# A change to a kernel

A Trainium2 kernel in raw Bass. Each change is traced through the code before it is run; then its result is given, and at the end why.

## The inputs

From the reference program:

~~~python
kernel_name = 'mk_xattn_seq_d4_seqx_r4_3fb1d8'
~~~

The reference program's inputs, by name, type and shape:

~~~text
x: float32 [16, 100, 512]
ctx_2048: float32 [16, 361, 512]
mask_Bx1xSxS2_ff0: float32 [16, 1, 100, 361]
mask_BxS2_bf1: bool [16, 361]
L0_xattn_Wq: float32 [512, 512]
L0_xattn_bq: float32 [512]
L0_xattn_Wk: float32 [512, 128]
L0_xattn_bk: float32 [128]
L0_xattn_Wv: float32 [512, 128]
L0_xattn_bv: float32 [128]
L0_xattn_Wo: float32 [512, 512]
L0_xattn_bo: float32 [512]
L0_xattn_gamma: float32 [512]
L0_xattn_beta: float32 [512]
L1_xattn_ln1_w: float32 [512]
L1_xattn_ln1_b: float32 [512]
L1_xattn_ln2_w: float32 [512]
L1_xattn_ln2_b: float32 [512]
L1_xattn_maa_x: float32 [512]
L1_xattn_maa_w1: float32 [512, 160]
L1_xattn_maa_w2: float32 [5, 32, 512]
L1_xattn_maa_stack: float32 [1, 5, 512]
L1_xattn_time_decay: float32 [512]
L1_xattn_td_w1: float32 [512, 64]
L1_xattn_td_w2: float32 [64, 512]
L1_xattn_u: float32 [32, 16, 1]
L1_xattn_Wr: float32 [512, 512]
L1_xattn_Wk: float32 [512, 512]
L1_xattn_Wv: float32 [512, 512]
L1_xattn_Wg: float32 [512, 512]
L1_xattn_Wo: float32 [512, 512]
L1_xattn_gn_w: float32 [512]
L1_xattn_gn_b: float32 [512]
L1_xattn_ffn_maa_k: float32 [512]
L1_xattn_ffn_maa_r: float32 [512]
L1_xattn_Wfk: float32 [512, 512]
L1_xattn_Wfr: float32 [512, 512]
L1_xattn_Wfv: float32 [512, 512]
L2_xattn_ln1_w: float32 [512]
L2_xattn_ln1_b: float32 [512]
L2_xattn_q_w: float32 [512, 512]
L2_xattn_q_b: float32 [512]
L2_xattn_k_w: float32 [512, 512]
L2_xattn_k_b: float32 [512]
L2_xattn_v_w: float32 [512, 512]
L2_xattn_v_b: float32 [512]
L2_xattn_cproj_w: float32 [512, 512]
L2_xattn_cproj_b: float32 [512]
L2_xattn_ln2_w: float32 [512]
L2_xattn_ln2_b: float32 [512]
L2_xattn_fc_w: float32 [512, 2048]
L2_xattn_fc_b: float32 [2048]
L2_xattn_proj_w: float32 [2048, 512]
L2_xattn_proj_b: float32 [512]
L3_xattn_ln1_w: float32 [512]
L3_xattn_ln1_b: float32 [512]
L3_xattn_ln2_w: float32 [512]
L3_xattn_ln2_b: float32 [512]
L3_xattn_maa_x: float32 [512]
L3_xattn_maa_w1: float32 [512, 160]
L3_xattn_maa_w2: float32 [5, 32, 512]
L3_xattn_maa_stack: float32 [1, 5, 512]
L3_xattn_time_decay: float32 [512]
L3_xattn_td_w1: float32 [512, 64]
L3_xattn_td_w2: float32 [64, 512]
L3_xattn_u: float32 [32, 16, 1]
L3_xattn_Wr: float32 [512, 512]
L3_xattn_Wk: float32 [512, 512]
L3_xattn_Wv: float32 [512, 512]
L3_xattn_Wg: float32 [512, 512]
L3_xattn_Wo: float32 [512, 512]
L3_xattn_gn_w: float32 [512]
L3_xattn_gn_b: float32 [512]
L3_xattn_ffn_maa_k: float32 [512]
L3_xattn_ffn_maa_r: float32 [512]
L3_xattn_Wfk: float32 [512, 512]
L3_xattn_Wfr: float32 [512, 512]
L3_xattn_Wfv: float32 [512, 512]
~~~

## The kernel

This version passes the check below. Parts that the changes do not touch are left out, as marked.

~~~python
from contextlib import ExitStack
import numpy as np
import concourse.bass as bass
from concourse import mybir
F32 = mybir.dt.float32
F32R = mybir.dt.float32r
MASK = mybir.dt.from_np(np.dtype(bool))
ALU = mybir.AluOpType
ACT = mybir.ActivationFunctionType
B, L, S, D = 16, 100, 361, 512
P = 128
C = D // P
T = B * L
NB = 2
N = NB * L
G = B // NB
# ... lines 17 to 19 left out
DM, DD = 32, 64
F = 2048
SC = [(0, 128), (128, 128), (256, S - 256)]
FLT = float(np.finfo(np.float32).max)
ARENA = 53200
# ... lines 25 to 27 left out
        self.sem, self.per = sem, per
    def at(self, i, n=0):
        return i * self.per + n + 1
def ds(i, n):
    return bass.ds(i * n, n)
class Region:
    def __init__(self, arena, start):
        self.arena, self.at = arena, start
    def take(self, *shape):
        n = int(np.prod(shape))
        v = self.arena[:, self.at:self.at + n]
# ... lines 39 to 47 left out
class Core:
    def __init__(self, nc, ctx, dram):
        self.nc, self.ctx, self.dram, self.signals = nc, ctx, dram, []
        self.arena = ctx.enter_context(nc.sbuf_tensor("arena", [P, ARENA], F32))
        r = Region(self.arena, 0)
# ... lines 53 to 59 left out
        self.epsc = r.take(2)
        self.st = r.take(C, 2, B)
        self.own = r.at
# ... lines 63 to 69 stand in the diff
    def new_signal(self, name, per=1):
        self.signals.append(Signal(self.ctx.enter_context(self.nc.semaphore(name)), per))
        return self.signals[-1]
    def part(self, w, m, rows=P):
        return self.psum[0:rows, 2 * w + m // 2, (m % 2) * N:(m % 2) * N + N]
    def load(self, sp, quarters):
        x = self.dram["xT"].rearrange("p (c t) -> p c t", c=C)
        for q in quarters:
            tokens = slice(q * 2 * N, (q + 1) * 2 * N)
            told = self.input_rest if q else self.input_head
            sp.dma_start(self.X[:, :, tokens], x[:, :, tokens]).then_inc(told.sem, 16)
            if q == 1:
# ... lines 82 to 87 stand in the diff
                    sp.wait_ge(*after.early)
                    waited = 1
                if b > after.left and waited < 2:
                    sp.wait_ge(*after.done)
                    waited = 2
            sp.dma_start(self.arena[:, a:b], source(a, b)).then_inc(told(n), 16)
        if after and waited < 2:
# ... lines 95 to 103 stand in the diff
        else:
            eng.wait_ge(self.input_head.sem, self.input_head.at(1))
            eng.wait_ge(self.input_rest.sem, self.input_rest.at(1))
            eng.wait_ge(self.constants.sem, self.constants.at(1))
class Layer:
    def __init__(self, sync, tensor, vector, scalar, gpsimd, done, early, left, pieces):
        self.sync, self.tensor, self.vector, self.scalar, self.gpsimd = sync, tensor, vector, scalar, gpsimd
        self.done, self.early, self.left, self.pieces = done, early, left, pieces
def two(v):
    return v.rearrange("p (a b) n -> p a (b n)", a=2)
def program(nc, dram, out_dram, layers=(0, 1, 2, 3)):
    with ExitStack() as ctx:
        core = Core(nc, ctx, dram)
        shared = RwkvMemory(core)
        stack, after = [], None
        for n in layers:
            if n % 2 == 0:
                stack.append((mha_attention if n else gqa_attention)(core, f"L{n}", after))
            else:
                stack.append(rwkv(core, shared, f"L{n}", 0 if n == 1 else G, after))
            after = stack[-1]
        block = ctx.enter_context(nc.Block())
# ... lines 126 to 132 stand in the diff
            x = out_dram.rearrange("p (c t) -> p c t", c=C)
            with sp.Fori(0, n) as g:
                sp.wait_ge(*done(g))
                sp.dma_start(x[:, :, ds(g, T // n)], core.X[:, :, ds(g, T // n)]).then_inc(core.stored.sem, 16)
# ... lines 137 to 142 stand in the diff
        def _(pe):
            for layer in stack:
                layer.tensor(pe)
# ... lines 146 to 153 left out
def norm_signals(core, name, per=2):
    return [core.new_signal(f"{name}_{n}", per) for n in ("mu", "cen", "sq", "var", "lnv", "rstd", "nrm")]
class Norm:
    def __init__(self, core, told, nth, eps, mean_in, var_in):
        self.core, self.nth, self.eps = core, nth + 1, eps
        self.mean_ps, self.var_ps = (core.bank[b][:, 0:N] for b in (mean_in, var_in))
        self.mu, self.cen, self.sq, self.var, self.lnv, self.rstd, self.nrm = told
    def memory(self, r, rs=None):
        self.yc, self.s2 = r.take(C, N), r.take(C, N)
        self.rs = r.take(N) if rs is None else rs
        return self
    def pe_mean(self, pe, src, i):
        for c in range(C):
            mm = pe.matmul(self.mean_ps, self.core.mean_w, src(c), start=c == 0, stop=c == C - 1)
        mm.then_inc(self.mu.sem, 1)
# ... lines 169 to 175 left out
    def pe_var(self, pe, i):
        pe.wait_ge(self.sq.sem, self.sq.at(i, self.nth))
        for c in range(C):
            mm = pe.matmul(self.var_ps, self.core.mean_w, self.s2[:, c, :], start=c == 0,
                           stop=c == C - 1)
        mm.then_inc(self.var.sem, 1)
    def act_rstd(self, act, i):
        act.wait_ge(self.var.sem, self.var.at(i, self.nth))
        act.activation(self.rs, self.var_ps, ACT.Ln,
                       bias=self.core.epsc[:, self.eps:self.eps + 1]).then_inc(self.lnv.sem, 1)
# ... lines 186 to 193 left out
def project(pe, core, w, weight, src, k_chunks=C, m_chunks=range(C)):
    for m in m_chunks:
        for k in range(k_chunks):
            mm = pe.matmul(core.part(w, m), weight[:, k, m * P:(m + 1) * P], src(k), start=k == 0,
                           stop=k == k_chunks - 1)
    return mm
VEC = ["ln1_w", "ln1_b", "maa_x", "stack0", "stack1", "stack2", "stack3", "stack4", "time_decay", "u", "gn_w",
       "gn_b", "ln2_w", "ln2_b", "ffn_maa_k", "ffn_maa_r", "zero"]
RWKV_SIGNALS = dict(
    weights=16 * 5, weights_back=16 * 4, columns=3, v_out=32,
# ... lines 204 to 211 left out
BACK = DM * 2
class RwkvMemory:
    def __init__(self, core):
        r = Region(core.arena, core.own)
        start = r.at
        self.W = {}
        for n in ("r", "k", "v", "g"):
            self.W[n] = r.take(C, D)
        self.w1 = r.take(C, 5 * DM)
        self.w2 = r.take(D)
        self.low = r.take(D)
# ... lines 223 to 226 left out
        for n in ("o", "fr", "fk", "fv"):
            self.W[n] = r.take(C, D)
        self.start, q = start, C * D
# ... lines 230 to 254 left out
def rwkv(core, m, name, base, after):
# ... lines 256 to 259 left out
    def wait(eng, n, i, k=0):
# ... lines 261 to 267 left out
    def pairs(v, cc):
# ... lines 269 to 280 left out
    def sync(sp):
        n = len(m.front_spans)
        core.load_weights(sp, after, m.front_spans + m.back_spans,
                          lambda a, b: dram[name + "_w"][:, a - m.start:b - m.start],
                          lambda k: sem("weights" if k < n else "weights_back"))
# ... lines 286 to 307 left out
    def turns(eng, body):
        core.wait_before(eng, after)
        wait(eng, "weights", occ + 1)
# ... lines 311 to 319 left out
    def tensor(pe):
        def body(i, g, front, rec, back, tail):
            f, b, t = i + 1, i - 1, i - 2
            def reduce(pair, j):
                wait(pe, "r_states", j, 2 * pair + 2)
                for n in (2 * pair, 2 * pair + 1):
                    cc, q, _, t0 = item(n)
                    rv = m.ring[n % 4].rearrange("p (h c) (b e) -> p h (c b) e", h=2, b=NB)
                    for h in range(2):
                        r0 = 32 * (t0 + h)
                        mm = pe.matmul(psum[r0:r0 + 32, 6, 0:2 * N], core.red_w[:, 24 - 8 * q:56 - 8 * q],
                                       rv[:, h, :, 0:L], start=q == 0, stop=q == 3)
                mm.then_inc(sem("r_states_sum"), 1)
            def project_half(n, src, h, bank, told):
                for j in range(2):
                    for k in range(C):
                        c = 2 * h + j
                        mm = pe.matmul(chunk(bank, j), m.W[n][:, k, c * P:(c + 1) * P], src[:, k, :], start=k == 0,
                                       stop=k == C - 1)
                mm.then_inc(sem(told), 1)
            def heads(weight, src, told):
                for c in range(C):
                    mm = pe.matmul(chunk(4 + c // 2, c % 2), weight, src[:, c, :], start=True, stop=True)
                mm.then_inc(sem(told), 1)
            def mix(x):
                w, th, r0 = (m.w2, m.tha, DM * x) if x < 4 else (m.low, m.thl, BACK)
                for c in range(C):
                    mm = pe.matmul(chunk(4 + c // 2, c % 2), w[r0:r0 + DM, c * P:(c + 1) * P], th[r0:r0 + DM, :],
                                   start=True, stop=True)
                mm.then_inc(sem("mix_sum"), 1)
# ... lines 350 to 411 left out
            if front:
# ... lines 413 to 417 left out
                for k in range(C):
                    mm = pe.matmul(chunk(7, 1, BACK, BACK + DM), m.w1[:, k, P:P + DM], m.xx[:, k, :], start=k == 0,
                                   stop=k == C - 1)
                mm.then_inc(sem("mix_hidden_sum"), 1)
# ... lines 422 to 458 left out
            if front:
                wait(pe, "mixed", f, 2)
                for k in range(C):
                    mm = pe.matmul(chunk(3, 0, 0, DD), m.td1[:, k, :], m.xm[1][:, k, :], start=k == 0, stop=k == C - 1)
                mm.then_inc(sem("decay_hidden_sum"), 1)
# ... lines 464 to 471 left out
            if front:
                wait(pe, "decay_hidden", f, 1)
                wait(pe, "mix_term", f, 16)
                for c in range(C):
                    mm = pe.matmul(chunk(4 + c // 2, c % 2), m.low[0:DD, c * P:(c + 1) * P], m.thl[0:DD, :], start=True,
                                   stop=True)
                mm.then_inc(sem("decay_sum"), 1)
# ... lines 479 to 493 left out
    def vector(dve):
# ... lines 495 to 671 left out
        core.wait_before(dve, after)
        wait(dve, "weights", occ + 1)
# ... lines 674 to 677 left out
    def scalar(act):
        def body(i, g, front, rec, back, tail):
# ... lines 680 to 689 left out
            def decay(j, cc):
                for h in range(2):
                    dst = m.we[:, cc, 2 * h:2 * h + 2].rearrange("p c (b e) -> p (c b) e", b=NB)[:, :, 1:E]
                    act.activation(dst, pairs(m.e1, cc), ACT.Exp, scale=-1.0).then_inc(sem("decay"), 1)
# ... lines 694 to 731 left out
            if back:
# ... lines 733 to 735 left out
                act.activation(two(m.ors), wide[2], ACT.Ln, bias=core.epsc[:, 0:1]).then_inc(sem("head_log_var"), 1)
# ... lines 737 to 794 left out
            if back:
# ... lines 796 to 798 left out
                for c in range(C):
                    act.activation(m.xs2[:, c, :, 1:E], seq(m.n2.yc)[:, c], ACT.Identity, bias=vec("ln2_b", c),
# ... lines 801 to 807 left out
            if front:
                wait(act, "decay_sum", f, 1)
                for c in range(C):
                    act.activation(m.e1[:, c, :], chunk(4 + c // 2, c % 2), ACT.Exp, bias=vec("time_decay", c)).then_inc(
# ... lines 812 to 834 left out
    def gpsimd(pool):
        def body(i, g, front, rec, back, tail):
# ... lines 837 to 840 left out
            for n in range(16):
                if rec:
# ... lines 843 to 845 left out
                    rb = pairs(m.r, n // 8).unsqueeze(1).broadcast_to([P, 2, 2 * NB, L])
# ... lines 847 to 863 left out
def gqa_attention(core, name, after):
    X, part, dram, bank, ident = core.X, core.part, core.dram, core.bank, core.ident
    s = lambda n, per=1: core.new_signal(name + "_" + n, per)
    KV, H, TURNS = P, 64, B // 2
    QUADS = H // 4
    scale = -1.0 / np.sqrt(D // 32)
    parity, one, minus_one = core.hmask[:, 0:2], core.hmask[:, 2:3], core.hmask[:, 3:4]
    r = Region(core.arena, core.own)
    start = r.at
    Wq = r.take(C, D)
    Wk = r.take(C, KV)
    Wv = r.take(C, KV)
    ctxt = [r.take(C, S) for _ in range(2)]
    kT = [r.take(S) for _ in range(2)]
    raw = r.take(S)
    nmask = [r.take(S) for _ in range(2)]
# ... lines 880 to 882 left out
    pT = [r.take(3, 4, 4 * L) for _ in range(2)]
    spread_rden = r.take(4 * L)
    nmx, den, rden, carry = (r.take(H) for _ in range(4))
    rden_rows = r.take(4, 4, 2, 16)
    left = r.at
    Wo = r.take(C, D)
    vec = r.take(26, C)
    bv_rows = r.take(KV)
    w_end = r.at
# ... lines 892 to 894 left out
    s2 = [n.s2.rearrange("p c n -> p (c n)") for n in norms]
    sm = [s2[0][:, 0:S], s2[0][:, S:2 * S], s2[1][:, 0:S], s2[1][:, S:2 * S]]
# ... lines 897 to 903 stand in the diff
    mask_in = s("mask", 32)
    mask_ready, q_masked = s("mask_ready", 2), s("qm", 4)
    k_sum, v_sum, k_ready, v_ready = s("k_sum", 2), s("v_sum", 6), s("k_ready", 2), s("v_ready", 8)
# ... lines 907 to 913 stand in the diff
    pairs = G // 2
    def spans(a, b, n):
        step = -(-(b - a) // n)
        return [(a + k * step, min(b, a + (k + 1) * step)) for k in range(n)]
    def turns(eng, step):
        for q in range(QUADS):
            step(0, q, True, False)
        with eng.Fori(1, TURNS - 1) as t:
            for q in range(QUADS):
                step(t, q, False, False)
        for q in range(QUADS + 6):
            step(TURNS - 1, q, False, True)
    def there(q, first):
# ... lines 927 to 933 stand in the diff
            if not first:
                sp.wait_ge(v_sum.sem, v_sum.at(t, 3 * u - 3))
            sp.dma_start(ctxt[u], dram["ctxT"][bass.ds(b, 1)].rearrange("o p c s -> p (o c) s")).then_inc(
# ... lines 937 to 943 left out
        with sp.Fori(1, TURNS) as t:
            for u in range(2):
                loads(t, sp.snap(2 * t + u), u, False)
# ... lines 947 to 953 stand in the diff
                    pe.wait_ge(q_ready.sem, q_ready.at(t, 4 * u - 4))
                src = lambda k: X[:, k, bass.ds(t * (2 * N) + u * N, N)]
                project(pe, core, 2 + u, Wq, src).then_inc(q_sum.sem, 1)
        if not after:
# ... lines 958 to 973 stand in the diff
            a, n = SC[j]
            if j == 0:
                pe.wait_ge(k_ready.sem, k_ready.at(t, u + 1))
                if u or not first:
                    pe.wait_ge(rden_spread.sem, rden_spread.at(t, u))
            for k in range(C):
                mm = pe.matmul(bank[6][0:n, j * P:(j + 1) * P], ctxt[u][:, k, a:a + n], Wv[:, k, :], start=k == 0,
                               stop=k == C - 1)
            mm.then_inc(v_sum.sem, 1)
        def spread_reciprocals(t, u, last):
            pe.wait_ge(rden_repeated.sem, rden_repeated.at(t, 2 * u + 2))
            if not (last and u):
                pe.wait_ge(k_ready.sem, k_ready.at(t, u + 2))
            for g in range(4):
                mm = pe.matmul(bank[6][:, g * L:(g + 1) * L], rden_rows[0:L, g].rearrange("l n o d -> l (n o d)"),
                               ident[0:L, 0:L], start=True, stop=True)
# ... lines 990 to 997 stand in the diff
            w = SC[j][1]
            for n in range(4):
                mm = pe.matmul(bank[5][32 * n:32 * n + 32, 0:4 * L], vs[m // 2 % 2][0:w, j, 2 * n + m % 2, :],
                               pT[m % 2][0:w, j, n, :], start=m % 2 == 0 and j == 0, stop=m % 2 == 1 and j == 2)
            if j == 2:
                mm.then_inc(weighted_sum.sem, 1)
        def step(t, q, first, last):
            u, o, g = q // 8, q % 8 // 4, q % 4
            def transposes(pair):
                if not there(q - 1, first):
                    return
                for n in pair:
# ... lines 1010 to 1019 stand in the diff
                    mm.then_inc(probs_transposed.sem, 1)
            if q < QUADS:
                if q % 8 == 0:
                    pe.wait_ge(q_masked.sem, q_masked.at(t, 2 * u + 2))
                    pe.wait_ge(k_ready.sem, k_ready.at(t, u + 1))
                if q or not first:
                    pe.wait_ge(scores_masked.sem, scores_masked.at(t, 4 * q))
                for n in range(4):
                    a = slice(32 * n, 32 * n + 32)
                    pe.matmul(bank[n][0:L, 0:S], qm[u][a, o, g, :], kT[u][a, :], start=True,
# ... lines 1030 to 1037 left out
            if q < QUADS:
# ... lines 1039 to 1042 left out
                if not (last and u):
                    if q % 8 == 4:
                        keys(t, u + 1, (0,))
                    if q % 8 == 5:
                        keys(t, u + 1, (1, 2))
                    if q % 8 == 6:
                        keys(t, u + 1, (3,))
# ... lines 1050 to 1056 stand in the diff
            for u in range(2):
                pe.wait_ge(residual_added.sem, residual_added.at(t))
                src = lambda k: qT[:, k, bass.ds(t * (2 * N) + u * N, N)]
# ... lines 1060 to 1072 left out
        with pe.Fori(0, pairs - 1) as t:
            behind_it(t, True)
        behind_it(pairs - 1, False)
    def vector(dve):
        core.wait_before(dve, after)
        dve.wait_ge(weights.sem, weights.at(1))
        for u in range(2):
            dve.memset(vs[u], 0.0).then_inc(zeroed.sem, 1)
        for p in pr:
            dve.memset(p[:, S:3 * P], 0.0).then_inc(zeroed.sem, 1)
        def queries(t):
            for u in range(2):
                dve.wait_ge(q_sum.sem, q_sum.at(t, u + 1))
                for c in range(C):
                    dve.tensor_scalar(qT[:, c, bass.ds(t * (2 * N) + u * N, N)], part(2 + u, c), vec_("bq", c), scale,
                                      ALU.add, ALU.mult).then_inc(q_ready.sem, 1)
        with dve.Fori(0, pairs) as t:
            queries(t)
        def values(t, u):
            dve.wait_ge(v_sum.sem, v_sum.at(t, 3 * u + 3))
            for j0, j1, w in ((0, 2, P), (2, 3, SC[2][1])):
                for odd in range(2):
                    src = bank[6][0:w, j0 * P:j1 * P].rearrange("p (j a o d) -> p j a o d", a=4, o=2, d=16)
                    bias = bv_rows[0:w].rearrange("p (a o d) -> p a o d", a=4, o=2)[:, :, odd]
                    dst = vs[u][0:w, j0:j1].rearrange("p j (a o) d -> p j a o d", o=2)
                    dve.tensor_tensor(dst[:, :, :, odd, 16 * odd:16 * odd + 16], src[:, :, :, odd],
                                      bias.unsqueeze(1).broadcast_to([w, j1 - j0, 4, 16]),
                                      ALU.add).then_inc(v_ready.sem, 1)
        def step(t, q, first, last):
            u = q // 8
            def masked_scores(n):
                if q >= QUADS:
# ... lines 1105 to 1110 left out
                dve.tensor_tensor_reduce(out=sm[n][0:L], in0=bank[n][0:L, 0:S], in1=nmask[u][0:L],
                                         scale=1.0, scalar=FLT, op0=ALU.add, op1=ALU.min,
                                         accum_out=nmx[0:L, k:k + 1]).then_inc(scores_masked.sem, 1)
            def copy(n):
                if not there(q - 1, first):
# ... lines 1116 to 1122 stand in the diff
                                bank[7][:, 0:3 * L].rearrange("p (j l) -> p j l", j=3)).then_inc(copied_by_dve.sem, 1)
            if q < QUADS and q % 8 == 0:
                dve.wait_ge(mask_ready.sem, mask_ready.at(t, u + 1))
# ... lines 1126 to 1131 stand in the diff
                dve.reciprocal(rden[0:L, c:c + 32], den[0:L, c:c + 32]).then_inc(reciprocal_ready.sem, 1)
            masked_scores(3)
            copy(3)
            if q < QUADS and q % 8 == 3:
                values(t, u)
            if q % 8 == 4:
                if there(q - 12, first):
                    dve.wait_ge(weighted_sum.sem, weighted_sum.at(t, 2 * u))
                    dve.wait_ge(rden_spread.sem, rden_spread.at(t, u))
                    dve.tensor_tensor(qT[:, :, bass.ds(t * (2 * L) + (u - 1) * L, L)],
                                      bank[5][:, 0:4 * L].rearrange("p (h l) -> p h l", h=4),
# ... lines 1143 to 1148 left out
        def residual(t):
            for u in range(2):
                dve.wait_ge(out_sum.sem, out_sum.at(t, u + 1))
                x = xo(t, u)
                for c in range(C):
                    dve.scalar_tensor_tensor(x[:, c, :], part(2 + u, c), vec_("bo", c), x[:, c, :], ALU.add,
# ... lines 1155 to 1165 left out
        with dve.Fori(0, pairs - 1) as t:
            behind_it(t, True)
        behind_it(pairs - 1, False)
# ... lines 1169 to 1177 stand in the diff
                if q >= QUADS:
                    return
                k = 4 * q + n
# ... lines 1181 to 1183 left out
                act.activation(pr[k % 8][0:L, 0:S], sm[n][0:L], ACT.Exp, bias=nmx[0:L, k:k + 1],
                               scale=-1.0, accum_out=den[0:L, k:k + 1]).then_inc(exp_ready.sem, 1)
            def copy(n):
                if not there(q - 1, first):
                    return
                m = (q - 1) // 4
                act.wait_ge(probs_transposed.sem, probs_transposed.at(t, 4 * (q - 1) + n + 1))
# ... lines 1191 to 1203 stand in the diff
            if q % 8 == 1 and there(q - 8, first):
                act.wait_ge(rden_sum.sem, rden_sum.at(t, u))
                act.wait_ge(attention_ready.sem, attention_ready.at(t, u - 1))
                act.activation(spread_rden, bank[6][:, 0:4 * L], ACT.Copy).then_inc(rden_spread.sem, 1)
# ... lines 1208 to 1214 stand in the diff
            for u in range(2):
                norms[u].act_square(act, t)
            for u in range(2):
                norms[u].act_rstd(act, t)
            for u in range(2):
                norms[u].wait_scaled(act, t)
                for c in range(C):
# ... lines 1222 to 1228 stand in the diff
                                   parity[:, o:o + 1].unsqueeze(2).broadcast_to([P, C, L]),
                                   ALU.mult).then_inc(q_masked.sem, 1)
# ... lines 1231 to 1233 left out
            pool.tensor_tensor(nmask[u][0:L], raw[0:L], minus_one[0:L].broadcast_to([L, S]),
# ... lines 1235 to 1246 left out
        with pool.Fori(1, TURNS) as t:
# ... lines 1248 to 1253 left out
    return Layer(sync, tensor, vector, scalar, gpsimd, (norm_ready.sem, norm_ready.at(pairs)),
                 (attention_ready.sem, attention_ready.at(TURNS)), left,
                 (pairs, lambda t: (norm_ready.sem, norm_ready.at(t, 8))))
def mha_attention(core, name, after):
    X, part, dram, bank, ident = core.X, core.part, core.dram, core.bank, core.ident
    s = lambda n, per=1: core.new_signal(name + "_" + n, per)
    H, TURNS = 32, B // 2
    QUADS = H // 4
    scale = -1.0 / np.sqrt(D // 16)
    r = Region(core.arena, core.own)
    start = r.at
    Wq = r.take(C, D)
    Wk = r.take(C, D)
    Wv = r.take(C, D)
    Wo = r.take(C, D)
    vec = r.take(26, C)
    w_end = r.at
# ... lines 1271 to 1274 left out
    ctxt = [r.take(C, S) for _ in range(2)]
    kT = [r.take(C, S) for _ in range(2)]
    nmask = [r.take(S) for _ in range(2)]
    vs = [r.take(3, D) for _ in range(2)]
    qs = [r.take(C, L) for _ in range(2)]
    pr = [r.take(3 * P) for _ in range(8)]
    pT = [r.take(3, 4, L) for _ in range(2)]
    nmx, den, rden, carry = (r.take(H) for _ in range(4))
    masks = r.take(B * S // 4).bitcast(MASK)
    r2 = Region(core.arena, over)
    fc = r2.take(C, F)
    pj = r2.take(F // P, D)
    hid = [r2.take(F // P, N) for _ in range(2)]
    left = start + 3 * C * D
# ... lines 1289 to 1291 left out
    sm = [s2[0][:, 0:S], s2[0][:, S:2 * S], s2[1][:, 0:S], s2[1][:, S:2 * S]]
    VN = ["ln1_w", "ln1_b", "q_b", "k_b", "v_b", "cproj_b", "ln2_w", "ln2_b", "proj_b"]
    def vec_(n, c):
        return vec[:, VN.index(n), c:c + 1]
    weights = s("weights", 64)
    q_sum, q_ready, q_normed = s("q_sum", 2), s("q_ready", 8), s("q_normed", 8)
    ctx_in, mask_in = [s(f"ctx{u}", 16) for u in range(2)], s("mask", 16)
    mask_ready, q_copied = s("mask_ready", 2), s("q_copied", 2)
    k_sum, v_sum, k_ready, v_ready = s("k_sum", 8), s("v_sum", 6), s("k_ready", 8), s("v_ready", 6)
    zeroed = s("zeroed", 8)
    scores_ready, scores_masked, exp_ready = s("scores", H), s("scores_masked", H), s("exp", H)
    reciprocal_ready, probs_ready, probs_transposed = s("reciprocal", QUADS), s("probs", H), s("probs_transposed", H)
    copied_by_act, copied_by_dve = s("copied_by_act", H // 2), s("copied_by_dve", H // 2)
    weighted_sum, attention_ready = s("weighted_sum", QUADS), s("attention_ready", 2)
# ... lines 1306 to 1308 left out
    pairs = G // 2
# ... lines 1310 to 1312 left out
    def spans(a, b, n):
        step = -(-(b - a) // n)
        return [(a + k * step, min(b, a + (k + 1) * step)) for k in range(n)]
    def turns(eng, step):
        for q in range(QUADS):
            step(0, q, True, False)
        with eng.Fori(1, TURNS - 1) as t:
            for q in range(QUADS):
                step(t, q, False, False)
        for q in range(QUADS + 2):
            step(TURNS - 1, q, False, True)
    def there(q, first):
        return q < QUADS and (q >= 0 or not first)
    def sync(sp):
        core.load_weights(sp, after, spans(start, left, 2) + spans(left, w_end, 2),
                          lambda a, b: dram[name + "_w"][:, a - start:b - start], lambda k: weights.sem)
        every = dram["mask2"].rearrange("b s -> (b s)").unsqueeze(0).broadcast_to([L, B * S])
        sp.dma_start(masks[0:L], every).then_inc(mask_in.sem, 16)
        def loads(t, b, u, first):
            if not first:
                sp.wait_ge(v_sum.sem, v_sum.at(t, 3 * u - 3))
            sp.dma_start(ctxt[u], dram["ctxT"][bass.ds(b, 1)].rearrange("o p c s -> p (o c) s")).then_inc(
# ... lines 1335 to 1346 left out
    def tensor(pe):
        core.wait_before(pe, after)
        pe.wait_ge(weights.sem, weights.at(1))
# ... lines 1350 to 1355 left out
        def queries(t, first):
            for u in range(2):
                if not first:
                    pe.wait_ge(q_ready.sem, q_ready.at(t, 4 * u - 4))
                pe.wait_ge(q_normed.sem, q_normed.at(t, 4 * u + 4))
                project(pe, core, 2 + u, Wq, lambda k: yq[u][:, k, :]).then_inc(q_sum.sem, 1)
# ... lines 1362 to 1368 left out
        pe.wait_ge(q_ready.sem, q_ready.at(pairs))
        def key_part(t, u, c, k):
            if k == 0:
                if c == 0:
                    pe.wait_ge(ctx_in[u % 2].sem, ctx_in[u % 2].at(t, 16 * (1 + u // 2)))
                if c >= 2:
                    pe.wait_ge(k_ready.sem, k_ready.at(t, 4 * u + c - 1))
                else:
                    pe.wait_ge(v_ready.sem, v_ready.at(t, 3 * u - c))
            mm = pe.matmul(bank[6 + c % 2][:, 0:S], Wk[:, k, c * P:(c + 1) * P], ctxt[u % 2][:, k, :],
                           start=k == 0, stop=k == C - 1)
            if k == C - 1:
                mm.then_inc(k_sum.sem, 1)
        def value_part(t, u, j, k):
            a, n = SC[j]
            if k == 0:
                if j < 2:
                    pe.wait_ge(k_ready.sem, k_ready.at(t, 4 * u + 3 + j))
                else:
                    pe.wait_ge(v_ready.sem, v_ready.at(t, 3 * u + 1))
            mm = pe.matmul(bank[6 + j % 2][0:n, :], ctxt[u % 2][:, k, a:a + n], Wv[:, k, :], start=k == 0,
                           stop=k == C - 1)
            if k == C - 1:
                mm.then_inc(v_sum.sem, 1)
        def scores(t, q, first):
# ... lines 1394 to 1396 left out
            pe.wait_ge(k_ready.sem, k_ready.at(t, 4 * u + c + 1))
            if q or not first:
                pe.wait_ge(scores_masked.sem, scores_masked.at(t, 4 * q))
            for n in range(4):
                a = slice(32 * n, 32 * n + 32)
                pe.matmul(bank[n][0:L, 0:S], qs[u][a, c, :], kT[u][a, c, :], start=True, stop=True).then_inc(scores_ready.sem, 1)
        def weighted(t, q):
            u, c = q // 4, q % 4
            pe.wait_ge(copied_by_act.sem, copied_by_act.at(t, 2 * q + 2))
            pe.wait_ge(copied_by_dve.sem, copied_by_dve.at(t, 2 * q + 2))
# ... lines 1407 to 1409 left out
            for j, (a, w) in enumerate(SC):
                for n in range(4):
                    h = 4 * c + n
                    mm = pe.matmul(bank[5][32 * n:32 * n + 32, c * L:(c + 1) * L], vs[u % 2][0:w, j, 32 * h:32 * h + 32],
                                   pT[q % 2][0:w, j, n, :], start=j == 0, stop=j == 2)
            mm.then_inc(weighted_sum.sem, 1)
        def transposes(t, q, n, first):
            h = 4 * q + n
            pe.wait_ge(probs_ready.sem, probs_ready.at(t, h + 1))
            if h or not first:
                if n % 2 == 0:
                    pe.wait_ge(copied_by_dve.sem, copied_by_dve.at(t, h // 2))
                else:
                    pe.wait_ge(copied_by_act.sem, copied_by_act.at(t, h // 2 + 1))
            for j in range(3):
                mm = pe.transpose(bank[4][:, j * L:(j + 1) * L], pr[h % 8][0:L, j * P:(j + 1) * P], ident[0:L, 0:L])
            mm.then_inc(probs_transposed.sem, 1)
# ... lines 1427 to 1452 left out
        def behind_it(t, more):
# ... lines 1454 to 1465 left out
            for q in range(8):
# ... lines 1467 to 1475 left out
                for m in range(4):
                    j = (q % 4) * 4 + m
                    for k in range(C):
                        mm = pe.matmul(part(2 + q % 2, m), fc[:, k, j * P:(j + 1) * P], norms[u].yc[:, k, :],
                                       start=k == 0, stop=k == C - 1)
                mm.then_inc(fc_sum.sem, 1)
# ... lines 1482 to 1489 left out
    def vector(dve):
        core.wait_before(dve, after)
        dve.wait_ge(weights.sem, weights.at(1))
        for p in pr:
            dve.memset(p[:, S:3 * P], 0.0).then_inc(zeroed.sem, 1)
# ... lines 1495 to 1500 left out
        def queries(t):
            for u in range(2):
                dve.wait_ge(q_sum.sem, q_sum.at(t, u + 1))
                for c in range(C):
                    dve.tensor_scalar(qT[:, c, bass.ds(t * (2 * N) + u * N, N)], part(2 + u, c), vec_("q_b", c), scale,
                                      ALU.add, ALU.mult).then_inc(q_ready.sem, 1)
# ... lines 1507 to 1514 left out
        def value_chunk(t, u, j):
            w = SC[j][1]
            dve.wait_ge(v_sum.sem, v_sum.at(t, 3 * u + j + 1))
            dve.tensor_copy(vs[u % 2][0:w, j], bank[6 + j % 2][0:w, :]).then_inc(v_ready.sem, 1)
        def step(t, q, first, last):
            u, more = q // 4, q < QUADS and not (last and q // 4)
            def copy(n):
                if not there(q - 1, first):
                    return
                dve.wait_ge(probs_transposed.sem, probs_transposed.at(t, 4 * (q - 1) + n + 1))
                if n == 1 and (q >= 3 or not first):
                    dve.wait_ge(weighted_sum.sem, weighted_sum.at(t, q - 2))
                dve.tensor_copy(pT[(q - 1) % 2][:, :, n],
                                bank[4][:, 0:3 * L].rearrange("p (j l) -> p j l", j=3)).then_inc(copied_by_dve.sem, 1)
# ... lines 1529 to 1596 left out
    def scalar(act):
        core.wait_before(act, after)
        act.wait_ge(weights.sem, weights.at(1))
        def norm_ahead(t, first):
# ... lines 1601 to 1604 left out
            for u in range(2):
# ... lines 1606 to 1608 left out
                for c in range(C):
                    act.activation(yq[u][:, c, :], norms[u].yc[:, c, :], ACT.Identity, bias=vec_("ln1_b", c),
                                   scale=vec_("ln1_w", c)).then_inc(q_normed.sem, 1)
# ... lines 1612 to 1614 left out
        def keys(t, u, c):
            act.wait_ge(k_sum.sem, k_sum.at(t, 4 * u + c + 1))
            act.activation(kT[u % 2][:, c, :], bank[6 + c % 2][:, 0:S], ACT.Identity,
                           bias=vec_("k_b", c)).then_inc(k_ready.sem, 1)
        def step(t, q, first, last):
            u = q // 4
            def copy(n):
                if not there(q - 1, first):
                    return
                act.wait_ge(probs_transposed.sem, probs_transposed.at(t, 4 * (q - 1) + n + 1))
                if n == 0 and (q >= 3 or not first):
                    act.wait_ge(weighted_sum.sem, weighted_sum.at(t, q - 2))
                act.activation(pT[(q - 1) % 2][:, :, n], bank[4][:, 0:3 * L].rearrange("p (j l) -> p j l", j=3),
                               ACT.Copy).then_inc(copied_by_act.sem, 1)
# ... lines 1629 to 1648 left out
        with act.Fori(0, pairs) as t:
# ... lines 1650 to 1653 left out
            for u in range(2):
                norms[u].wait_scaled(act, t + behind)
                for c in range(C):
                    y = norms[u].yc[:, c, :]
                    act.activation(y, y, ACT.Identity, bias=vec_("ln2_b", c),
                                   scale=vec_("ln2_w", c)).then_inc(norm_ready.sem, 1)
            for q in range(8):
                act.wait_ge(fc_sum.sem, fc_sum.at(t, q + 1))
                for m in range(4):
                    j = (q % 4) * 4 + m
                    act.activation(hid[q // 4][:, j, :], part(2 + q % 2, m), GELU,
                                   bias=vec[:, 9 + j // 4, j % 4:j % 4 + 1]).then_inc(hidden_ready.sem, 1)
    def gpsimd(pool):
        pool.wait_ge(q_ready.sem, q_ready.at(pairs))
# ... lines 1668 to 1677 left out
    return Layer(sync, tensor, vector, scalar, gpsimd, (mlp_added.sem, mlp_added.at(pairs)),
                 (attention_ready.sem, attention_ready.at(TURNS)), left,
                 (pairs, lambda t: (mlp_added.sem, mlp_added.at(t, 8))))
# ... lines 1681 to 1757 left out
def kernel(**inputs):
# ... lines 1759 to 1762 left out
    dram = {n: nc.dram_tensor(n, a.shape, mybir.dt.from_np(a.dtype), kind="ExternalInput").ap()
            for n, a in arrays.items()}
    dram["v_rows"] = nc.dram_tensor("v_rows", [2 * G, 2, P, 4 * E], F32, kind="Internal").ap()
# ... lines 1766 to 1770 left out
~~~

## The check

Each version is built for the chip and then run in the instruction-level simulator with its race detector on. The run must end, and the outputs must be finite and agree with the reference within bounds. A version can fail by a data race, a semaphore race, a deadlock, NaN or inf, wrong values, a read of memory that it has not written, or a refusal by the build. The simulator fills memory that was never written with NaN and refuses most reads of bytes that still belong to an earlier tile.

## Change 1, to the kernel above

~~~diff
--- before.py
+++ after.py
@@ -63,7 +63,7 @@
         self.psum = ctx.enter_context(nc.psum_tensor("psum", [P, 8, 512], F32))
         self.bank = [self.psum[:, i, :] for i in range(8)]
         self.wide = [self.psum[:, 2 * i:2 * i + 2, 0:2 * N] for i in range(4)]
-        self.input_head = self.new_signal("input_head", 16)
+        self.input_head = self.new_signal("input_head", 32)
         self.input_rest = self.new_signal("input_rest", 48)
         self.constants = self.new_signal("constants", 16)
         self.stored = self.new_signal("stored", 16)
@@ -82,6 +82,9 @@
                 sp.dma_start(self.arena[:, C * T:self.own], self.dram["const"]).then_inc(self.constants.sem, 16)
     def load_weights(self, sp, after, spans, source, told):
         waited = 0
+        if not after:
+            (a, b), spans = spans[0], spans[1:]
+            sp.dma_start(self.arena[:, a:b], source(a, b)).then_inc(self.input_head.sem, 16)
         for n, (a, b) in enumerate(spans):
             if after:
                 if b <= after.left and waited == 0:
@@ -95,9 +98,11 @@
             sp.wait_ge(*after.done)
         if not after:
             self.load(sp, (1, 2, 3))
-    def lead(self, sp):
+    def lead(self, pool):
         for s in self.signals:
-            sp.sem_inc(s.sem, 1)
+            if s is not self.input_head:
+                pool.sem_inc(s.sem, 1)
+        pool.sem_inc(self.input_head.sem, 1)
     def wait_before(self, eng, after):
         if after:
             eng.wait_ge(*after.done)
@@ -126,7 +131,6 @@
         @block.sync
         def _(sp):
             core.load(sp, (0,))
-            core.lead(sp)
             for layer in stack:
                 layer.sync(sp)
             n, done = after.pieces
@@ -137,6 +141,7 @@
             sp.wait_ge(core.stored.sem, core.stored.at(n))
         @block.gpsimd
         def _(pool):
+            core.lead(pool)
             for layer in stack:
                 layer.gpsimd(pool)
         @block.tensor
@@ -897,7 +902,7 @@
     VN = ["bq", "bk", "bv", "bo", "gamma", "beta"]
     def vec_(n, c):
         return vec[:, VN.index(n), c:c + 1]
-    weights = s("weights", 64)
+    weights = s("weights", 48 if after else 32)
     q_sum = s("q_sum", 2)
     q_ready = s("q_ready", 8)
     ctx_in = [s(f"ctx{u}", 16) for u in range(2)]
@@ -907,7 +912,7 @@
     zeroed = s("zeroed", 10)
     scores_ready, scores_masked, exp_ready = s("scores", H), s("scores_masked", H), s("exp", H)
     probs_transposed = s("probs_transposed", H)
-    copied_by_act, copied_by_dve = s("copied_by_act", 3 * QUADS), s("copied_by_dve", QUADS)
+    copied_by_act, copied_by_dve = s("copied_by_act", H // 2), s("copied_by_dve", H // 2)
     weighted_sum, reciprocal_ready, rden_repeated = s("weighted_sum", 4), s("reciprocal", 2), s("rden_repeated", 4)
     rden_sum, rden_spread, attention_ready = s("rden_sum", 2), s("rden_spread", 2), s("attention_ready", 2)
     out_sum, residual_added, norm_ready = s("out_sum", 2), s("residual_added", 8), s("norm_ready", 8)
@@ -927,7 +932,7 @@
         return q < QUADS and (q >= 0 or not first)
     def sync(sp):
         n = C * D + 2 * C * KV
-        core.load_weights(sp, after, spans(start, start + n, 2) + spans(left, w_end, 2),
+        core.load_weights(sp, after, [(start, start + C * D), (start + C * D, start + n), (left, w_end)],
                           lambda a, b: dram[name + "_w"][:, a - start:b - start] if b <= start + n else
                           dram[name + "_w"][:, n + a - left:n + b - left], lambda k: weights.sem)
         def loads(t, b, u, first):
@@ -947,7 +952,7 @@
     def tensor(pe):
         if after:
             core.wait_before(pe, after)
-        pe.wait_ge(weights.sem, weights.at(1))
+            pe.wait_ge(weights.sem, weights.at(1))
         def queries(t, first):
             for u in range(2):
                 if not first:
@@ -958,16 +963,16 @@
             pe.wait_ge(core.input_head.sem, core.input_head.at(1))
         queries(0, True)
         core.wait_before(pe, after)
-        with pe.Fori(1, pairs) as t:
+        pe.wait_ge(weights.sem, weights.at(1))
+        with pe.Fori(1, pairs - 1) as t:
             queries(t, False)
-        pe.wait_ge(q_ready.sem, q_ready.at(pairs))
-        def keys(t, u, chunks):
+        def keys(t, u, chunks, at=6):
             if 0 in chunks:
                 n = ctx_in[u % 2]
                 pe.wait_ge(n.sem, n.at(t, 16 * (1 + u // 2)))
                 pe.wait_ge(v_ready.sem, v_ready.at(t, 4 * u))
             for k in chunks:
-                mm = pe.matmul(bank[6][:, 0:S], Wk[:, k, :], ctxt[u % 2][:, k, :], start=k == 0, stop=k == C - 1)
+                mm = pe.matmul(bank[at][:, 0:S], Wk[:, k, :], ctxt[u % 2][:, k, :], start=k == 0, stop=k == C - 1)
             if C - 1 in chunks:
                 mm.then_inc(k_sum.sem, 1)
         def values(t, u, j, first):
@@ -990,8 +995,8 @@
             mm.then_inc(rden_sum.sem, 1)
         def weighted(t, m, j):
             if j == 0:
-                pe.wait_ge(copied_by_act.sem, copied_by_act.at(t, 12 * m + 12))
-                pe.wait_ge(copied_by_dve.sem, copied_by_dve.at(t, 4 * m + 4))
+                pe.wait_ge(copied_by_act.sem, copied_by_act.at(t, 8 * m + 8))
+                pe.wait_ge(copied_by_dve.sem, copied_by_dve.at(t, 8 * m + 8))
                 if m % 2 == 0:
                     pe.wait_ge(v_ready.sem, v_ready.at(t, 4 * (m // 2) + 4))
                     pe.wait_ge(attention_ready.sem, attention_ready.at(t, m // 2))
@@ -1010,10 +1015,10 @@
                     h = 4 * (q - 1) + n
                     pe.wait_ge(exp_ready.sem, exp_ready.at(t, h + 1))
                     if h >= 2 or not first:
-                        if n == 1:
-                            pe.wait_ge(copied_by_dve.sem, copied_by_dve.at(t, q - 1))
+                        if n % 2 == 0:
+                            pe.wait_ge(copied_by_act.sem, copied_by_act.at(t, h // 2))
                         else:
-                            pe.wait_ge(copied_by_act.sem, copied_by_act.at(t, 3 * (q - 1) + max(0, n - 1)))
+                            pe.wait_ge(copied_by_dve.sem, copied_by_dve.at(t, h // 2))
                     for j in range(3):
                         mm = pe.transpose(bank[4 + 3 * (n % 2)][:, j * L:(j + 1) * L], pr[h % 8][0:L, j * P:(j + 1) * P],
                                           ident[0:L, 0:L])
@@ -1050,7 +1055,9 @@
             transposes((2, 3))
             if q < QUADS and q % 8 == 1:
                 values(t, u, 0, first)
-        keys(0, 0, range(C))
+        keys(0, 0, range(C), 0)
+        queries(pairs - 1, False)
+        pe.wait_ge(q_ready.sem, q_ready.at(pairs))
         turns(pe, step)
         pe.wait_ge(attention_ready.sem, attention_ready.at(TURNS))
         def output(t):
@@ -1116,7 +1123,7 @@
                     return
                 m = (q - 1) // 4
                 dve.wait_ge(probs_transposed.sem, probs_transposed.at(t, 4 * (q - 1) + n + 1))
-                if (q - 1) % 4 == 0 and (m >= 2 or not first):
+                if n == 1 and (q - 1) % 4 == 0 and (m >= 2 or not first):
                     dve.wait_ge(weighted_sum.sem, weighted_sum.at(t, m - 1))
                 at = L * ((q - 1) % 4)
                 dve.tensor_copy(pT[m % 2][:, :, n, at:at + L],
@@ -1126,6 +1133,7 @@
             masked_scores(0)
             masked_scores(1)
             masked_scores(2)
+            copy(1)
             if q % 8 == 0 and there(q - 8, first):
                 c = 32 * ((u - 1) % 2)
                 dve.wait_ge(exp_ready.sem, exp_ready.at(t, 32 * u))
@@ -1169,9 +1177,9 @@
     def scalar(act):
         core.wait_before(act, after)
         act.wait_ge(weights.sem, weights.at(1))
-        def keys(t, u):
+        def keys(t, u, at=6):
             act.wait_ge(k_sum.sem, k_sum.at(t, u + 1))
-            act.activation(kT[u % 2], bank[6][:, 0:S], ACT.Identity, bias=vec_("bk", 0)).then_inc(k_ready.sem, 1)
+            act.activation(kT[u % 2], bank[at][:, 0:S], ACT.Identity, bias=vec_("bk", 0)).then_inc(k_ready.sem, 1)
         def step(t, q, first, last):
             u = q // 8
             def exponential(n):
@@ -1191,13 +1199,12 @@
                 if n == 0 and (q - 1) % 4 == 0 and (m >= 2 or not first):
                     act.wait_ge(weighted_sum.sem, weighted_sum.at(t, m - 1))
                 at = L * ((q - 1) % 4)
-                act.activation(pT[m % 2][:, :, n, at:at + L], bank[4 + 3 * (n % 2)][:, 0:3 * L].rearrange("p (j l) -> p j l", j=3),
+                act.activation(pT[m % 2][:, :, n, at:at + L], bank[4][:, 0:3 * L].rearrange("p (j l) -> p j l", j=3),
                                ACT.Copy).then_inc(copied_by_act.sem, 1)
             if q < QUADS and q % 8 == 0 and (u or not first):
                 act.wait_ge(reciprocal_ready.sem, reciprocal_ready.at(t, u - 1))
             exponential(0)
             copy(0)
-            copy(1)
             exponential(1)
             if q < QUADS and q % 8 == 7 and not (last and u):
                 keys(t, u + 1)
@@ -1208,7 +1215,7 @@
             exponential(2)
             exponential(3)
             copy(2)
-        keys(0, 0)
+        keys(0, 0, 0)
         act.wait_ge(zeroed.sem, zeroed.at(1))
         turns(act, step)
         with act.Fori(0, pairs) as t:
@@ -1222,7 +1229,7 @@
                     act.activation(X[:, c, bass.ds(t * (2 * N) + u * N, N)], norms[u].yc[:, c, :], ACT.Identity,
                                    bias=vec_("beta", c), scale=vec_("gamma", c)).then_inc(norm_ready.sem, 1)
     def gpsimd(pool):
-        pool.wait_ge(q_ready.sem, q_ready.at(pairs))
+        pool.wait_ge(q_ready.sem, q_ready.at(1))
         def masked(t, u, first):
             for o in range(2):
                 pool.tensor_tensor(qm[u][:, o], qT[:, :, bass.ds(t * (2 * L) + u * L, L)],
~~~

### Trace

1. Hunks in order.
 - `input_head` per 16→32.
 - `load_weights`: with no `after`, span 0 is loaded first and counted on `input_head`.
 - `lead` takes `pool` and increments `input_head` last; it moves from the sync block to the gpsimd block.
 - GQA `weights` is 48 or 32; `copied_by_act` and `copied_by_dve` become `H // 2`.
 - Weight spans become Wq, Wk+Wv, and (left, w_end).
 - PE's weights wait moves after `queries(0, True)`; the loop becomes `Fori(1, pairs - 1)`; the first keys use bank 0, followed by `queries(pairs - 1)` and the `q_ready` wait.
 - `weighted` and `transposes` get new counts.
 - DVE gains `copy(1)`; ACT loses it and reads bank 4 only.
 - ACT's first keys read bank 0.
 - Pool waits `q_ready.at(1)`.

2. `input_head`. `at(1)` = 32+0+1 = 33. Increments are 16 from X quarter 0, 16 from span 0, and 1 from `lead`, total 33. The Trainium skill's DMA page warns that two DMAs on one semaphore make partial counts meaningless; only the full sum is waited for here, and nothing else increments it. It closes.

3. Spans. `(a, b), spans = spans[0], spans[1:]` leaves two spans, 32 counts, and `weights.at(1)` = 33. With `after`, three spans give 48 and 49. The source for span 2 has b > start+n, so its columns start at n; spans 0 and 1 join at start+C*D. All columns stay covered, and Wq is exactly C*D.

4. PE's early read. `queries(0, True)` reads `Wq` (span 0) and X tokens 0 to 399. N=200, so quarter 0 is 400 tokens. Both are covered by 33 on `input_head`. Wk, Wv and Wo are read only after the moved `weights` wait. DVE and ACT keep their own waits on all loads before using `vec`. It closes.

5. Does moving `lead` to Pool leave a wait that other increments can meet? `lead` increments every other signal before `input_head`, all on Pool in program order. PE, DVE and ACT pass 33 only after the whole of `lead`, so their increments follow it. DMA counts may interleave with the +1: `ctx_in` first waits at(0,16) = 17, which needs all 16 and the 1; its next DMA waits `v_sum.at(1, -3)` = 4, from PE. `input_rest` needs 49 and `constants` 17, each the full total. PE's `v_ready.at(0,0)` = 1 is met by `lead` already ordered before. It closes.

6. Query loop. G=8, so `pairs` = 4. PE runs t=0, then 1 and 2, then keys, then 3. At t=3, u=0 the wait is `q_ready.at(3,-4)` = 21, meaning t=2's u=0 chunks are evacuated from banks 4 and 5; u=1 waits for 25. DVE's `Fori(0, pairs)` takes the same four in order and does not wait for keys, so no cycle arises. Keys wait only on `ctx_in` and the initial `v_ready`.

7. Bank 0. PE writes `bank[0][:, 0:S]` (361 of 512 fp32), and ACT reads it after `k_sum` = 2. Query projections meanwhile use `part(2 + u, ...)`, banks 4 to 7, so there is no shared bank. The next writer of bank 0 is the scores of step 0, behind `k_ready.at(0,1)`, posted when ACT's read completes. Bank 6 and the transpose banks are next used after `q_ready.at(pairs)` = 33. It closes.

8. Pool's earlier start. 9 on `q_ready` means tokens 0 to 399 of `qT` are finished, and `masked` for turn 0 reads tokens 0 to 199. DVE reached that count after `wait_before`, so the constants (`parity`, `minus_one`) have landed. Turn 1 ends at token 399. Turn 2 needs token 400 onwards: only two `qm` buffers exist, so reuse should follow PE's scores, which follow PE's `q_ready.at(pairs)`. The waits inside `masked` are among the left-out lines; the concurrent DVE writes of `qT` are in other columns.

9. Copy counts. H=64, QUADS=16, so each turn has 32 even and 32 odd heads. ACT runs `copy(0)` and `copy(2)` from bank 4; DVE runs `copy(1)` and `copy(3)` from bank 7. PE writes `bank[4 + 3 * (n % 2)]`, which agrees.

10. Transpose waits. Head h reuses the bank of h-2. Even h=6: heads 0, 2, 4 give 3 = h//2. Odd h=7: 1, 3, 5 give 3. At t=1, q=0: h=-4 gives -2, value 32-2+1 = 31, prior-turn heads through 58, which is h-2 for head 60. h=-3 also floors to -2, prior odd heads through 59. h=-2 and -1 give -1, also right. The first pair h=0,1 needs no wait, since banks 4 and 7 are drained. It closes.

11. `weighted` and pT. Group m has 16 heads; 8m+8 on each semaphore is every copy through it. For overwrite, DVE's first copy of a group is now n=1, and it carries the `weighted_sum.at(t, m - 1)` wait; n=3 follows on the same queue. ACT waits at n=0. At m=2 the count is groups 0 and 0 only, the earlier user of pT[0]. Index m=-1 at q=0 gives pT[1] and offset 3L, as group 3 needs. The wait is not lost.

12. Can `copy(1)` before `masked_scores(3)` close a cycle? At step q it needs transpose n=1 of q-1, which needs exponentials of step q-1 and earlier copies. PE's n=3 then needs `copy(1)`, and n=2 needs ACT `copy(0)`; ACT reaches that after exponential 0, from masked score 0, already issued by DVE. The four score matmuls of step q precede `transposes((2, 3))`. None needs masked score 3 of q. The weighted wait at q=4m+1 concerns group m-2, copied by step 4m-4; attention at step 12 already expects group 1, so that sum is due by step 4m.

13. The reciprocal at q%8 == 0 now follows `copy(1)`. If PE called `spread_reciprocals` in step 8 ahead of `transposes((0, 1))`, it would wait on `rden_repeated`, behind a DVE stuck in `copy(1)`. The call site is left out. ACT consumes `rden_sum` at q%8 == 1 and `values` follows at the end of that step, so a call in step 9 is compatible and safe. No printed line establishes a cycle.

14. Engine rules: VectorE reads one PSUM tensor in `copy(1)` and writes SBUF; Pool touches no PSUM. `copy(1)` has the same operand form as `copy(3)`. Legal.

15. Weighing: every printed count matches its producers. The riskiest new access is the bank 0 keys with the following scores, closed by `pe.wait_ge(k_ready.sem, k_ready.at(t, u + 1))`. The remaining doubt is the hidden place of `spread_reciprocals` and the hidden waits of `masked`. The forecast is a pass.

Correction to step 11: at m=2 the count `weighted_sum.at(t, 1)` covers group 0, the earlier user of pT[0]; the finding stands.

Verdict before the run: it passes the check (chance of passing: 84 in 100).

### Result

The version passed the check. It also gave the right result on a Trainium2 chip.

## Why change 1 passed

A near version failed with a semaphore race:

~~~text
SemaphoreRace: DVE (I-16861) waits for semaphore $189 L0_q_sum >= 2, which can be met by Pool (I-1144) (incremented it to 1), PE (I-1963) (incremented it to 2) and also by PE (I-1963) (incremented it to 2), PE (I-1979) (incremented it to 3): on hardware the wait may pass after either.
~~~

From that version to this one:

~~~diff
--- before.py
+++ after.py
@@ -101,5 +101,7 @@
     def lead(self, pool):
         for s in self.signals:
-            pool.sem_inc(s.sem, 1)
+            if s is not self.input_head:
+                pool.sem_inc(s.sem, 1)
+        pool.sem_inc(self.input_head.sem, 1)
     def wait_before(self, eng, after):
         if after:
@@ -965,5 +967,5 @@
         with pe.Fori(1, pairs - 1) as t:
             queries(t, False)
-        def keys(t, u, chunks):
+        def keys(t, u, chunks, at=6):
             if 0 in chunks:
                 n = ctx_in[u % 2]
@@ -971,5 +973,5 @@
                 pe.wait_ge(v_ready.sem, v_ready.at(t, 4 * u))
             for k in chunks:
-                mm = pe.matmul(bank[6][:, 0:S], Wk[:, k, :], ctxt[u % 2][:, k, :], start=k == 0, stop=k == C - 1)
+                mm = pe.matmul(bank[at][:, 0:S], Wk[:, k, :], ctxt[u % 2][:, k, :], start=k == 0, stop=k == C - 1)
             if C - 1 in chunks:
                 mm.then_inc(k_sum.sem, 1)
@@ -1054,5 +1056,5 @@
             if q < QUADS and q % 8 == 1:
                 values(t, u, 0, first)
-        keys(0, 0, range(C))
+        keys(0, 0, range(C), 0)
         queries(pairs - 1, False)
         pe.wait_ge(q_ready.sem, q_ready.at(pairs))
@@ -1176,7 +1178,7 @@
         core.wait_before(act, after)
         act.wait_ge(weights.sem, weights.at(1))
-        def keys(t, u):
+        def keys(t, u, at=6):
             act.wait_ge(k_sum.sem, k_sum.at(t, u + 1))
-            act.activation(kT[u % 2], bank[6][:, 0:S], ACT.Identity, bias=vec_("bk", 0)).then_inc(k_ready.sem, 1)
+            act.activation(kT[u % 2], bank[at][:, 0:S], ACT.Identity, bias=vec_("bk", 0)).then_inc(k_ready.sem, 1)
         def step(t, q, first, last):
             u = q // 8
@@ -1214,5 +1216,5 @@
             exponential(3)
             copy(2)
-        keys(0, 0)
+        keys(0, 0, 0)
         act.wait_ge(zeroed.sem, zeroed.at(1))
         turns(act, step)
~~~

The easiest place to break was the leading increment. `at` adds one to every target, and `lead` supplies that one. Change 1 moves `lead` to Pool, so sync no longer orders it ahead of the weight loads. PE needs 33 on `input_head` (two DMAs of 16 and one from `lead`) before its first query matmul. `lead` raises `input_head` last, after every other signal, so no PE increment can precede its signal's leading one. DVE and ACT pass the same 33 in `wait_before`.

The near version's loop raised all signals in creation order. `input_head` is created before `q_sum`, so PE could start while the increment of `q_sum` was still to come. The message says this: `q_sum >= 2` is met by Pool (I-1144) and PE (I-1963), or by PE (I-1963) and PE (I-1979). After the second pair, Pool's increment has not been needed.

Deciding rule, from the message: a wait must not be satisfiable by an increment that it did not count and that is ordered neither after the wait nor after the increments that it counted. Here `if s is not self.input_head:` and the closing `pool.sem_inc(self.input_head.sem, 1)` leave only one order. The chip run agreed.

The trace in hindsight. The forecast was right. Step 5 decided it: the leading increments come before `input_head`, and PE, DVE and ACT wait for 33. Step 2's sum of 33 supports it.

Step 11's "groups 0 and 0 only" is false: `weighted_sum.at(t, 1)` at t=0 is 2, the leading one plus group 0 alone; the trace corrected this at its end. The counts 21 and 25 in step 6 and 31 in step 10 recompute.

Step 8 rested on hidden waits in `masked` and step 13 on the hidden call of `spread_reciprocals`. The pass shows that neither made this version fail.

To carry over. When leading semaphore increments move to another engine's queue, check that the signal which releases the consumers is raised after all the others, and that every other compute engine which increments them waits for it.
